# A change to a kernel

A Trainium2 kernel in raw Bass. Each change is traced through the code before it is run; then its result is given, and at the end why.

## The inputs

From the reference program:

~~~python
kernel_name = 'mk_gnn_preln_d1_gnn_r8_3833f6'
~~~

The reference program's inputs, by name, type and shape:

~~~text
x: float32 [12500, 160]
src: int32 [200000]
dst: int32 [200000]
edge_attr_4: float32 [200000, 4]
edge_attr_64: float32 [200000, 64]
node_vec1: float32 [12500, 1]
L0_gnn_lin1_ws: float32 [64, 64]
L0_gnn_lin1_wv: float32 [32, 32]
L0_gnn_fc_w1: float32 [64, 64]
L0_gnn_fc_w2: float32 [64, 224]
L0_gnn_sc_ws: float32 [64, 96]
L0_gnn_sc_wv: float32 [32, 32]
L0_gnn_lin2_ws: float32 [96, 96]
L0_gnn_lin2_wv: float32 [128, 32]
~~~

## The kernel

This version passes the check below. Parts that the changes do not touch are left out, as marked.

~~~python
import math
from contextlib import ExitStack
import concourse.bass as bass
from concourse import mybir
F32 = mybir.dt.float32
I32 = mybir.dt.int32
F32R = mybir.dt.float32r
ALU = mybir.AluOpType
ACT = mybir.ActivationFunctionType
AX = mybir.AxisListType
P = 128
NODES, EDGES, FEAT = 12500, 200000, 160
NS, NV, HID, WNUM = 64, 32, 64, 224
VEC = 3 * NV
OUTS = 96
NODE_TILES = -(-NODES // P)
NODES_PAD = NODE_TILES * P
GROUP = 7
NODE_ITERS = NODE_TILES // (2 * GROUP)
assert NODE_ITERS * 2 * GROUP == NODE_TILES
TILES_W = 3
SLOTS = 64
STEP_TILES = 2 * TILES_W
PAIRS = STEP_TILES // 2
STEPS = -(-EDGES // (STEP_TILES * P))
STEPS += STEPS % 2
ITERS = STEPS // 2
TILES = (STEPS + 1) * STEP_TILES
WINDOWS = 2 * (STEPS + 1)
ACC_COLS = NODES_PAD + SLOTS
PASSES = -(-NODES // SLOTS)
M_A, M_C, M_FZ, M_DX, M_DY, M_B, M_DZ, M_FX, M_FY, MSG = 0, 64, 160, 192, 224, 256, 320, 352, 384, 416
MSG_ROW = M_DX + 2 * (M_FY - M_DX)
W_AB, W_C, W_F, W_D = 0, 128, 160, 192
TURNED_AT = (0, 192, 96)
B_ROW = (32, 0, 64)
CROSS = ((0, 0, 2, -1), (0, 96, 1, 1), (1, 64, 0, -1), (1, 96, 2, 1), (2, 0, 1, -1), (2, 32, 0, 1))
HALF = 160
BANK = 512
WARM_UP = 5
SC_S = 1.0 / math.sqrt(64.0)
SC_V = 1.0 / math.sqrt(32.0)
LIN2 = 0.25 / math.sqrt(HID)
LIN2_S = LIN2 / math.sqrt(96.0)
LIN2_V = LIN2 / math.sqrt(128.0)
def build(nc, x, a_t, src_t, dst_t, ea_t, es_t, lin1_ws, lin1_wv, fc_w1, fc_w2, sc_ws, sc_wv,
          lin2_ws, lin2_wv, y):
    table = nc.dram_tensor("h_table", (NODES_PAD, FEAT), F32, kind="Internal").ap()
    ctx = ExitStack()
    with ctx:
        def sb(name, shape, dt=F32):
            return ctx.enter_context(nc.sbuf_tensor(name, shape, dt))
        k = dict(
            ident=sb("ident", [P, P]), iota=sb("iota", [P, SLOTS]),
            wv=sb("wv", [P, 4, OUTS]), ws=sb("ws", [P, 2, OUTS]),
            fc1=sb("fc1", [P, P]), fc2=sb("fc2", [P, 2, WNUM], F32R),
            l1s=sb("l1s", [NS, NS]), l1v=sb("l1v", [VEC, VEC]),
            scs=sb("scs", [NS, OUTS]), scv=sb("scv", [VEC, OUTS]),
            a=sb("a", [P, NODE_TILES]),
            src=sb("src_sb", [P, TILES], I32), ea=sb("ea", [P, TILES, 4]),
            rel=sb("rel", [P, TILES]),
            base=sb("base", [1, 2 + WINDOWS], I32), span=sb("span", [1, 1], I32),
            acc=sb("acc", [OUTS, 2, ACC_COLS]),
        )
        setup(nc, k, a_t, src_t, dst_t, ea_t, lin1_ws, lin1_wv, fc_w1, fc_w2, sc_ws, sc_wv,
              lin2_ws, lin2_wv)
        node_stage(nc, k, x, table)
        with ExitStack() as inner:
            bufs = edge_buffers(nc, inner)
            edge_pass(nc, k, bufs, table, es_t, "first")
            further_passes(nc, k, bufs, table, es_t)
        finish_stage(nc, k, x, y)
def setup(nc, k, a_t, src_t, dst_t, ea_t, lin1_ws, lin1_wv, fc_w1, fc_w2, sc_ws, sc_wv,
          lin2_ws, lin2_wv):
    chunks = [(c, min(P, WINDOWS - c)) for c in range(0, WINDOWS, P)]
    nch = len(chunks)
    with ExitStack() as ctx:
        def sb(name, shape, dt=F32):
            return ctx.enter_context(nc.sbuf_tensor(name, shape, dt))
        def sem(name):
            return ctx.enter_context(nc.semaphore(name))
# ... lines 82 to 90 left out
        turned = [ctx.enter_context(nc.psum_tensor(f"turned{n}", [P, nch, P], F32)) for n in range(2)]
        spread = ctx.enter_context(nc.psum_tensor("spread", [P, 2 * BANK], F32))
# ... lines 93 to 103 left out
        s_chain = sem("vector_chain")
        block = ctx.enter_context(nc.Block())
        loads = []
        @block.sync
        def _(sp):
            sp.dma_start(dst_i[:, :], dst_t).then_inc(s_dst, 16)
            sp.wait_ge(s_zero, 4)
            wv, ws = k["wv"], k["ws"]
            to = [
                (k["fc1"][0:64, 0:64], fc_w1), (k["fc1"][64:128, 64:128], fc_w1),
                (fc2_in[0:64, :], fc_w2), (fc2_in[64:128, :], fc_w2),
                (k["l1s"][:, :], lin1_ws), (k["scs"][:, :], sc_ws),
                (ws[64:128, 0, :], lin2_ws[0:64, :]),
                (ws[32:64, 0, :], lin2_ws[64:96, :]), (ws[32:64, 1, :], lin2_ws[64:96, :]),
                (ws[64:96, 1, :], lin2_ws[64:96, :]),
            ]
            for c in range(3):
                d = slice(NV * c, NV * c + NV)
                to += [(k["l1v"][d, d], lin1_wv), (k["scv"][d, d], sc_wv)]
                at = B_ROW[c]
                to += [(wv[at:at + 64, c, d], lin2_wv[0:64, :]),
                       (wv[NV + NV * c:2 * NV + NV * c, 3, d], lin2_wv[64:96, :])]
            to += [(wv[row:row + NV, c, NV * i:NV * i + NV], lin2_wv[96:128, :]) for c, row, i, _ in CROSS]
            for dst, of in to:
                sp.dma_start(dst, of).then_inc(s_w, 16)
            loads.append(len(to))
            sp.wait_ge(s_tab, 48)
        @block.scalar
        def _(act):
            act.dma_start(k["src"][:, :], src_t).then_inc(s_tab, 16)
            act.dma_start(k["ea"][:, :, :], ea_t).then_inc(s_tab, 16)
            act.dma_start(k["a"][:, :], a_t).then_inc(s_tab, 16)
        @block.gpsimd
        def _(pool):
            pool.memset(k["ident"][:, :], 0.0).then_inc(s_ident, 1)
            pool.wait_ge(s_ident, 1)
            pool.affine_select(out=k["ident"][:, :], in_=k["ident"][:, :], compare_op=ALU.not_equal,
                               fill=1.0, base=0, pattern=[[-1, P]], channel_multiplier=1)\
                .then_inc(s_ident, 1)
            pool.iota(k["iota"][:, :], pattern=[[1, SLOTS]], base=0, channel_multiplier=0,
                      allow_small_or_imprecise_dtypes=True).then_inc(s_ident, 1)
            pool.memset(ones[:, :], 1.0).then_inc(s_ident, 1)
            pool.memset(k["acc"][:, :, NODES_PAD:ACC_COLS], 0.0).then_inc(s_ident, 1)
        @block.vector
        def _(dve):
            for t in ("wv", "ws"):
                dve.memset(k[t][:, :, :], 0.0).then_inc(s_zero, 1)
            dve.memset(k["fc1"][:, :], 0.0).then_inc(s_zero, 1)
            dve.memset(k["l1v"][:, :], 0.0)
            dve.memset(k["scv"][:, :], 0.0).then_inc(s_zero, 1)
            dve.memset(ends[:, :, :], 0.0).then_inc(s_chain, 1)
            dve.wait_ge(s_dst, 16)
            dve.tensor_copy(k["rel"][:, :], dst_i[:, :]).then_inc(s_chain, 1)
            dve.wait_ge(s_chain, 2)
            by_window = k["rel"][:, :].rearrange("p (w t) -> p w t", t=TILES_W)
            dve.tensor_reduce(least[:, :], by_window, axis=AX.X, op=ALU.min).then_inc(s_ends, 1)
            dve.tensor_reduce(most[:, :], by_window, axis=AX.X, op=ALU.max).then_inc(s_ends, 1)
            dve.wait_ge(s_turned, 2)
            for n, op in ((0, ALU.min), (1, ALU.max)):
                for j, (_, m) in enumerate(chunks):
                    dve.tensor_reduce(ends[0:m, n, j:j + 1], turned[n][0:m, j, :], axis=AX.X, op=op)\
                       .then_inc(s_chain, 1)
            dve.wait_ge(s_chain, 2 + 2 * nch)
            dve.wait_ge(s_ident, 3)
            for j in range(nch):
                last = dve.tensor_scalar(diag[:, j, :], k["ident"][:, :], ends[:, 0, j:j + 1], None, ALU.mult)
                last.then_inc(s_diag, 1)
            dve.tensor_sub(ends[:, 1, :], ends[:, 1, :], ends[:, 0, :]).then_inc(s_chain, 1)
            dve.wait_ge(s_chain, 3 + 2 * nch)
            dve.tensor_reduce(width[:, 0:1], ends[:, 1, :], axis=AX.X, op=ALU.max).then_inc(s_width, 1)
            dve.wait_ge(s_spread, 1)
            dve.tensor_copy(base_all[:, :], spread[:, 0:WINDOWS]).then_inc(s_chain, 1)
            dve.memset(k["base"][:, 0:2], NODES_PAD)
            dve.wait_ge(s_chain, 4 + 2 * nch)
            dve.tensor_copy(k["base"][:, 2:2 + WINDOWS], base_all[0:1, :])
            dve.tensor_tensor(by_window, by_window,
                              base_all[:, :].unsqueeze(2).broadcast_to([P, WINDOWS, TILES_W]),
                              ALU.subtract)
            dve.wait_ge(s_wturned, 1)
            dve.tensor_reduce(width[0:1, 1:2], spread[0:1, 2 * BANK - P:2 * BANK], axis=AX.X, op=ALU.max)\
               .then_inc(s_chain, 1)
            dve.wait_ge(s_chain, 5 + 2 * nch)
            dve.tensor_copy(k["span"][:, :], width[0:1, 1:2])
            dve.wait_ge(s_w, 16 * loads[0])
            dve.tensor_scalar_mul(k["l1s"][:, :], k["l1s"][:, :], SC_S)
            dve.tensor_scalar_mul(k["l1v"][:, :], k["l1v"][:, :], SC_V)
            dve.tensor_scalar_mul(k["scs"][:, :], k["scs"][:, :], SC_S)
            dve.tensor_scalar_mul(k["scv"][:, :], k["scv"][:, :], SC_V)
            wv, ws = k["wv"], k["ws"]
            dve.tensor_scalar_mul(ws[:, :, :], ws[:, :, :], LIN2_S).then_inc(s_chain, 1)
            dve.tensor_scalar_mul(wv[:, :, :], wv[:, :, :], LIN2_V).then_inc(s_chain, 1)
            dve.wait_ge(s_chain, 7 + 2 * nch)
            dve.tensor_scalar_mul(ws[32:64, :, :], ws[32:64, :, :], 1.0 / math.sqrt(3.0))
            dve.tensor_scalar_mul(ws[64:96, 1, :], ws[64:96, 1, :], 1.0 / math.sqrt(3.0))
            for c, row, i, sign in CROSS:
                w = wv[row:row + NV, c, NV * i:NV * i + NV]
                dve.tensor_scalar_mul(w, w, sign / math.sqrt(2.0))
            dve.tensor_copy(k["fc2"][:, 0, :], fc2_in[:, :]).then_inc(s_chain, 1)
            dve.wait_ge(s_chain, 8 + 2 * nch)
            dve.tensor_sub(k["fc2"][:, 1, :], fc2_in[:, :], k["fc2"][:, 0, :].bitcast(F32))
        @block.tensor
        def _(pe):
            pe.wait_ge(s_ident, 2)
            for n, ends_of in enumerate((least, most)):
                pe.wait_ge(s_ends, n + 1)
                for j, (c, m) in enumerate(chunks):
                    last = pe.transpose(turned[n][0:m, j, :], ends_of[:, c:c + m], k["ident"][:, :])
                last.then_inc(s_turned, 1)
            pe.wait_ge(s_ident, 4)
            pe.wait_ge(s_diag, nch)
            for j, (c, m) in enumerate(chunks):
                last = pe.matmul(spread[:, c:c + m], ones[:, :], diag[:, j, 0:m], start=True, stop=True)
            last.then_inc(s_spread, 1)
            pe.wait_ge(s_width, 1)
            pe.wait_ge(s_chain, 4 + 2 * nch)
            pe.transpose(spread[0:1, 2 * BANK - P:2 * BANK], width[:, 0:1], k["ident"][:, :])\
              .then_inc(s_wturned, 1)
def warm_up(pe, k, ps):
    for _ in range(WARM_UP):
        pe.matmul(ps[:, :], k["ident"][:, :], k["rel"][:, 0:BANK], start=True, stop=True)
def node_stage(nc, k, x, table):
    TURN = 2 * GROUP
    chunks = [(0, 4), (4, 7), (7, 11), (11, 14)]
    assert chunks[-1][1] == TURN
    x_v = x.rearrange("(t p) f -> p t f", p=P)
    table_v = table.rearrange("(t p) f -> p t f", p=P)
    with ExitStack() as ctx:
        def sb(name, shape, dt=F32):
            return ctx.enter_context(nc.sbuf_tensor(name, shape, dt))
        def sem(name):
            return ctx.enter_context(nc.semaphore(name))
        def pb(name):
            return [ctx.enter_context(nc.psum_tensor(f"{name}{n}", [P, BANK], F32)) for n in range(2)]
        xin = sb("xin", [P, TURN, FEAT])
        stats = sb("stats", [P, TURN, 6])
        mv = sb("mv", [P, TURN, 2])
        std = sb("std", [P, TURN])
        rstd = sb("rstd", [P, TURN])
        warm = sb("sqrt_table_loaded", [1, 1])
        shift = sb("shift", [P, TURN])
        h = sb("h", [P, TURN, FEAT])
        hts = sb("hts", [NS, 2, P])
        htv = sb("htv", [VEC, 2, P])
        rows = sb("rows", [P, TURN, FEAT])
        ps_ts, ps_tv = pb("scalars_turned"), pb("vectors_turned")
        ps_r, ps_s = pb("node_rows"), pb("node_self")
        x_in = [sem(f"x_in{c}") for c in range(len(chunks))]
        stats_ok = sem("stats_ready")
        stats_seen = sem("stats_seen")
        mv_ok = sem("mean_var_ready")
        var_ok = sem("var_ready")
        std_ok = sem("std_ready")
        rstd_ok = sem("rstd_ready")
        shift_ok = sem("shift_ready")
        h_ok = sem("h_ready")
        turned = sem("h_turned")
        hts_ok, htv_ok = sem("hT_scalars_ready"), sem("hT_vectors_ready")
        lin_ok = sem("linear1_done")
        rows_ok = sem("rows_ready")
        self_ok = sem("self_kept")
        out_done = [sem(f"rows_out{g}") for g in range(2)]
        rows_free = [sem(f"rows_free{g}") for g in range(2)]
        block = ctx.enter_context(nc.Block())
        def turns(engine, body):
            with engine.Fori(0, NODE_ITERS - 1) as i:
                body(i, 2 * TURN)
            body(NODE_ITERS - 1, TURN)
        def load(sp, turn, c):
            lo, hi = chunks[c]
            sp.dma_start(xin[:, lo:hi, :], x_v[:, bass.ds(turn * TURN + lo, hi - lo), :]).then_inc(x_in[c], 16)
        @block.sync
        def _(sp):
            for c in range(len(chunks)):
                load(sp, 0, c)
            with sp.Fori(0, NODE_ITERS - 1) as i:
                for c in range(len(chunks)):
                    sp.wait_ge(h_ok, i * TURN + chunks[c][1])
                    load(sp, i + 1, c)
        @block.gpsimd
        def _(pool):
            def store(i, g):
                pool.wait_ge(rows_ok, i * TURN + (g + 1) * GROUP + 2)
                pool.dma_start(table_v[:, bass.ds(i * TURN + g * GROUP, GROUP), :],
                               rows[:, g * GROUP:(g + 1) * GROUP, :]).then_inc(out_done[g], 16)
            for g in range(2):
                pool.sem_inc(rows_free[g], 1)
            store(0, 0)
            with pool.Fori(0, NODE_ITERS - 1) as i:
                for g in range(2):
                    store(i + g, 1 - g)
                    pool.wait_ge(out_done[g], 16 * i + 16)
                    pool.sem_inc(rows_free[g], 1)
            store(NODE_ITERS - 1, 1)
            for g in range(2):
                pool.wait_ge(out_done[g], 16 * NODE_ITERS)
        @block.vector
        def _(dve):
            def stat(i, t):
                for c, (lo, _) in enumerate(chunks):
                    if t % TURN == lo:
                        dve.wait_ge(x_in[c], 16 * (i + t // TURN) + 16)
                dve.bn_stats(stats[:, t % TURN, :], xin[:, t % TURN, :]).then_inc(stats_ok, 1)
            def mean_var(i, t):
                dve.wait_ge(stats_ok, i * TURN + t + GROUP)
                dve.sem_inc(stats_seen, 1)
                for n in range(t, t + GROUP):
                    dve.bn_aggr(mv[:, n % TURN, :], stats[:, n % TURN, :]).then_inc(mv_ok, 1)
                grp = slice(t % TURN, t % TURN + GROUP)
                dve.wait_ge(mv_ok, i * TURN + t + GROUP)
                dve.tensor_scalar_add(std[:, grp], mv[:, grp, 1], 1e-5).then_inc(var_ok, 1)
            def normal(i, t):
                grp = slice(t % TURN, t % TURN + GROUP)
                dve.wait_ge(std_ok, 2 * i + t // GROUP + 1)
                dve.reciprocal(rstd[:, grp], std[:, grp]).then_inc(rstd_ok, 1)
                dve.wait_ge(rstd_ok, 2 * i + t // GROUP + 1)
                dve.scalar_tensor_tensor(out=shift[:, grp], in0=mv[:, grp, 0], scalar=-1.0,
                                         in1=rstd[:, grp], op0=ALU.mult, op1=ALU.mult)\
                   .then_inc(shift_ok, 1)
            def row(i, t):
                if t % GROUP == 0:
                    dve.wait_ge(rows_free[t // GROUP], i + 1)
                dve.wait_ge(lin_ok, i * TURN + t + 1)
                dve.tensor_scalar(rows[:, t, :], ps_r[t % 2][:, 0:FEAT],
                                  k["a"][:, bass.ds(i * TURN + t, 1)], None, ALU.mult)\
                   .then_inc(rows_ok, 1)
            def body(i, until):
                for t in range(TURN):
                    dve.wait_ge(turned, i * TURN + t + 1)
                    dve.tensor_copy(hts[:, t % 2, :], ps_ts[t % 2][0:NS, 0:P]).then_inc(hts_ok, 1)
                    if t:
                        row(i, t - 1)
                    half = t // GROUP * GROUP + GROUP
                    if half < until:
                        at = t % GROUP
                        for n in ((0, 1), (2, 3), (4, 5, 6))[at] if at < 3 else ():
                            stat(i, half + n)
                        if at == 3:
                            mean_var(i, half)
                        if at == 4:
                            normal(i, half)
                row(i, TURN - 1)
            dve.sem_inc(rows_ok, 2)
            for t in range(GROUP):
                stat(0, t)
            mean_var(0, 0)
            normal(0, 0)
            turns(dve, body)
        @block.scalar
        def _(act):
            def relu(i, t):
                if t % GROUP == 0:
                    act.wait_ge(shift_ok, 2 * i + t // GROUP + 1)
                n = t % TURN
                act.activation(h[:, n, :], xin[:, n, :], ACT.Relu, bias=shift[:, n:n + 1],
                               scale=rstd[:, n:n + 1]).then_inc(h_ok, 1)
            def keep(i, t):
                act.wait_ge(lin_ok, i * TURN + t + 1)
                act.activation(k["acc"][:, :, bass.ds((i * TURN + t) * P, P)],
                               ps_s[t % 2][0:OUTS, 0:2 * P].rearrange("p (a n) -> p a n", a=2),
                               ACT.Copy).then_inc(self_ok, 1)
            def root(i, t):
                grp = slice(t % TURN, t % TURN + GROUP)
                act.wait_ge(var_ok, 2 * i + t // GROUP + 1)
                act.activation(std[:, grp], std[:, grp], ACT.Sqrt).then_inc(std_ok, 1)
            def body(i, until):
                act.activation(warm[:, :], k["ident"][0:1, 0:1], ACT.Sqrt)
                for t in range(TURN):
                    act.wait_ge(turned, i * TURN + t + 1)
                    act.activation(htv[:, t % 2, :], ps_tv[t % 2][0:VEC, 0:P], ACT.Copy).then_inc(htv_ok, 1)
                    if t + 2 < until:
                        relu(i, t + 2)
                    if t:
                        keep(i, t - 1)
                    half = t // GROUP * GROUP + GROUP
                    if half < until and t % GROUP == 3:
                        root(i, half)
                keep(i, TURN - 1)
            act.sem_inc(self_ok, 2)
            root(0, 0)
            relu(0, 0)
            relu(0, 1)
            turns(act, body)
        @block.tensor
        def _(pe):
            def turn(i, t):
                pe.wait_ge(h_ok, i * TURN + t + 1)
                pe.transpose(ps_tv[t % 2][0:VEC, 0:P], h[:, t % TURN, NS:FEAT], k["ident"][:, :])
                pe.transpose(ps_ts[t % 2][0:NS, 0:P], h[:, t % TURN, 0:NS], k["ident"][:, :])\
                  .then_inc(turned, 1)
            def body(i, until):
                for t in range(TURN):
                    if t + 1 < until:
                        turn(i, t + 1)
                    hs, hv = hts[:, t % 2, :], htv[:, t % 2, :]
                    pe.wait_ge(rows_ok, i * TURN + t + 1)
                    pe.wait_ge(hts_ok, i * TURN + t + 1)
                    pe.matmul(ps_r[t % 2][:, 0:NS], hs, k["l1s"][:, :], start=True, stop=True)
                    pe.wait_ge(htv_ok, i * TURN + t + 1)
                    pe.matmul(ps_r[t % 2][:, NS:FEAT], hv, k["l1v"][:, :], start=True, stop=True)
                    pe.wait_ge(self_ok, i * TURN + t + 1)
                    pe.matmul(ps_s[t % 2][0:OUTS, 0:P], k["scv"][:, :], hv, start=True, stop=True)
                    pe.matmul(ps_s[t % 2][0:OUTS, P:2 * P], k["scs"][:, :], hs, start=True, stop=True)\
                      .then_inc(lin_ok, 1)
            warm_up(pe, k, ps_r[0])
            turn(0, 0)
            turns(pe, body)
def edge_buffers(nc, ctx):
    def sb(name, shape, dt=F32):
        return ctx.enter_context(nc.sbuf_tensor(name, shape, dt))
    def pb(name, banks=1):
        return ctx.enter_context(nc.psum_tensor(name, [P, banks * BANK], F32))
    def sem(name):
        return ctx.enter_context(nc.semaphore(name))
# ... lines 417 to 443 left out
EDGE_SEMS = ("zeroed", "est_in", "idx_ok", "gathers_begun", "rows_in", "hid_mm", "hid_ok",
             "split_ok", "w_mm", "hot_ok", "s_ok", "s_act_ok", "msg_ok", "sum_mm", "sum_ok", "turn_mm", "turn_ok", "out_mm", "out_added")
def edge_pass(nc, k, b, table, es_t, name):
    with ExitStack() as ctx:
        block = ctx.enter_context(nc.Block(name=f"edges_{name}"))
        def load_scalars(sp, step, u):
            sp.dma_start(b["est"][:, u, :], es_t[bass.ds(step, 1), :, :].rearrange("s p e -> p (s e)"))\
              .then_inc(b["est_in"][u], 16)
        @block.sync
        def _(sp):
            for u in range(2):
                load_scalars(sp, u, u)
            with sp.Fori(0, ITERS - 1) as i:
                for u in range(2):
                    sp.wait_ge(b["hid_mm"], 2 * i + u + 1)
                    load_scalars(sp, 2 * i + 2 + u, u)
            sp.wait_ge(b["hid_mm"], STEPS - 1)
            load_scalars(sp, STEPS, 0)
            sp.wait_ge(b["est_in"][0], 16 * (ITERS + 1))
        @block.gpsimd
        def _(pool):
            pool.memset(b["zeros"][:, :], 0.0).then_inc(b["zeroed"], 1)
            def gather(step, u, nth):
                pool.tensor_copy(b["idx"][:, u, :], k["src"][:, bass.ds(step * STEP_TILES, STEP_TILES)])\
                    .then_inc(b["idx_ok"], 1)
                pool.wait_ge(b["idx_ok"], nth)
                pool.sem_inc(b["gathers_begun"], 1)
                for t in range(STEP_TILES):
                    pool.indirect_dma_start(
                        b["rows"][:, u, t, :], None, table[:, :],
                        bass.IndirectOffsetOnAxis(ap=b["idx"][:, u, t:t + 1], axis=0))\
                        .then_inc(b["rows_in"][u], 16)
            for u in range(2):
                gather(u, u, u + 1)
            with pool.Fori(0, ITERS - 1) as i:
                for u in range(2):
                    pool.wait_ge(b["msg_ok"], (2 * i + u) * PAIRS + PAIRS)
                    gather(2 * i + 2 + u, u, 2 * i + u + 3)
            for u in range(2):
                pool.wait_ge(b["rows_in"][u], ITERS * 16 * STEP_TILES)
        @block.scalar
        def _(act):
            def hidden(u, n):
                act.wait_ge(b["hid_mm"], n)
                scale = 1.0 / math.sqrt(64.0)
                ps = b["hid_ps"][:, 0:PAIRS * P]
                act.activation(b["hid2"][0:64, u, 0, :], ps[0:64, :], ACT.Silu, scale=scale)
                act.activation(b["hid2"][64:128, u, 1, :], ps[64:128, :], ACT.Silu, scale=scale)
                act.activation(b["hid"][:, u, :], ps, ACT.Silu, scale=scale).then_inc(b["hid_ok"], 1)
            def copy_sums(half, window):
                act.wait_ge(b["sum_mm"], window + 1)
                act.activation(b["sums"][:, half, :], b["sum_ps"][half][:, 0:2 * HALF], ACT.Copy)\
                   .then_inc(b["sum_ok"], 1)
            def copy_turned(half, flush):
                act.wait_ge(b["turn_mm"], flush)
                act.activation(b["turned"][:, half, :, :],
                               b["turn_ps"][:, 0:3 * P].rearrange("p (a n) -> p a n", a=3), ACT.Copy)\
                   .then_inc(b["turn_ok"], 1)
            def weigh(step, u):
                act.wait_ge(b["hot_ok"], step + 1)
                for t in range(STEP_TILES - 2, STEP_TILES):
                    for c in range(4):
                        last = act.activation(
                            b["s"][:, u, t, c, :], b["hot"][:, t, :], ACT.Copy,
                            scale=k["ea"][:, bass.ds(step * STEP_TILES + t, 1), c])
                last.then_inc(b["s_act_ok"], 1)
            act.wait_ge(b["zeroed"], 1)
            act.activation(b["turned"][:, 0, :, :],
                           b["zeros"][:, :].rearrange("p (a n) -> p a n", a=3), ACT.Copy)\
               .then_inc(b["turn_ok"], 1)
            act.activation(b["sums"][:, 1, :], b["zeros"][:, 0:2 * HALF], ACT.Copy)\
               .then_inc(b["sum_ok"], 1)
            hidden(0, 1)
            weigh(0, 0)
            with act.Fori(0, ITERS) as i:
                for u in range(2):
                    step = 2 * i + u
                    hidden(1 - u, step + 2)
                    copy_turned(1, 2 * step + 1)
                    copy_sums(0, 2 * step)
                    weigh(step + 1, 1 - u)
                    copy_turned(0, 2 * step + 2)
                    copy_sums(1, 2 * step + 1)
            copy_turned(1, 2 * STEPS + 1)
        @block.vector
        def _(dve):
            def onehots(step):
                dve.tensor_tensor(
                    b["hot"][:, :, :],
                    k["iota"][:, :].unsqueeze(1).broadcast_to([P, STEP_TILES, SLOTS]),
                    k["rel"][:, bass.ds(step * STEP_TILES, STEP_TILES)].unsqueeze(2)
                    .broadcast_to([P, STEP_TILES, SLOTS]), ALU.is_equal).then_inc(b["hot_ok"], 1)
            def weigh(step, u, p):
                dve.wait_ge(b["hot_ok"], step + 1)
                dve.tensor_tensor(
                    b["s"][:, u, 2 * p:2 * p + 2, :, :],
                    b["hot"][:, 2 * p:2 * p + 2, :].unsqueeze(2).broadcast_to([P, 2, 4, SLOTS]),
                    k["ea"][:, bass.ds(step * STEP_TILES + 2 * p, 2), :].unsqueeze(3)
                    .broadcast_to([P, 2, 4, SLOTS]), ALU.mult).then_inc(b["s_ok"], 1)
            def messages(u, p, pair):
                dve.wait_ge(b["w_mm"], pair + 1)
# ... lines 545 to 547 left out
                def blocks(v, at, count, stride, width):
                    near = v[:, :, at // stride * stride:at // stride * stride + count * stride]
                    off = at % stride
                    return near.rearrange("p t (k c) -> p t k c", k=count)[:, :, :, off:off + width]
# ... lines 552 to 562 left out
            def split(u, nth):
                dve.wait_ge(b["hid_ok"], nth)
                for t, first, second in ((0, slice(0, 64), slice(64, 128)), (1, slice(64, 128), slice(0, 64))):
                    last = dve.tensor_sub(b["hid2"][second, u, t, :], b["hid"][first, u, :],
                                          b["hid2"][first, u, t, :].bitcast(F32))
                last.then_inc(b["split_ok"], 1)
            def add(half, base):
                a = k["acc"][:, :, bass.ds(base, SLOTS)]
                out = b["out_ps"][0:OUTS, 0:2 * P].rearrange("p (a n) -> p a n", a=2)
                dve.tensor_tensor(a, a, out[:, :, half * SLOTS:(half + 1) * SLOTS], ALU.add)\
                   .then_inc(b["out_added"], 1)
            def bases(first, n):
                return nc.values_load_multi_w_load_instructions(
                    k["base"][0:1, bass.ds(first, n)], engines=(mybir.EngineType.DVE,), min_val=0,
                    max_val=NODES_PAD, skip_runtime_bounds_check_because="least dst, or the pad")[1]
# ... lines 578 to 607 left out
        def _(pe):
            def hidden(u, nth):
                pe.wait_ge(b["est_in"][u], 16 * nth)
                pe.matmul(b["hid_ps"][:, 0:PAIRS * P], k["fc1"][:, :], b["est"][:, u, :],
                          start=True, stop=True).then_inc(b["hid_mm"], 1)
            def weights(u, p):
                for t in range(2):
                    for part in range(2):
                        last = pe.matmul(b["w_ps"][p][:, t * WNUM:(t + 1) * WNUM],
                                         b["hid2"][:, u, t, p * P:(p + 1) * P], k["fc2"][:, part, :],
                                         start=part == 0, stop=part == 1)
                last.then_inc(b["w_mm"], 1)
            def sum_tile(u, t):
                first, end = t % TILES_W == 0, t % TILES_W == TILES_W - 1
                ps = b["sum_ps"][t // TILES_W]
                m = b["msg"][:, t // 2, t % 2, :]
                s0, sx, sy, sz = (b["s"][:, u, t, c, :] for c in range(4))
                dx_fy = m[:, M_DX:].rearrange("p (k c) -> p k c", k=2)[:, :, 0:NV]
                lo, hi = ps[0:64, :], ps[64:128, :]
                for out, lhs, rhs, start, stop in (
                    (lo[:, HALF:2 * HALF], s0, m[:, M_A:M_A + HALF], first, end),
                    (hi[:, HALF:2 * HALF], sz, m[:, M_FZ:M_FZ + HALF], first, end),
                    (lo[:, 0:HALF], sx, m[:, M_DY:M_DY + HALF], False, end),
                    (hi[:, 0:3 * NV], sy, m[:, M_B:M_B + 3 * NV], False, end),
                    (hi[:, 3 * NV:HALF], sy, dx_fy, False, end),
                ):
                    last = pe.matmul(out, lhs, rhs, start=start, stop=stop, skip_group_check=True)
                return last
            def turn(half):
                sums = b["sums"][:, half, :]
                for n, c in enumerate(TURNED_AT):
                    last = pe.transpose(b["turn_ps"][:, n * P:(n + 1) * P], sums[:, c:c + P], k["ident"][:, :])
                last.then_inc(b["turn_mm"], 1)
            def linear2():
                def piece(n, half):
                    return b["turned"][:, :, n, half * SLOTS:(half + 1) * SLOTS]
                out = b["out_ps"][0:OUTS, :]
                wv, ws = k["wv"], k["ws"]
                vec = [(wv[:, 0, :], piece(0, 0)), (wv[:, 1, :], piece(0, 1)),
                       (wv[:, 3, :], piece(1, 0)), (wv[:, 2, :], piece(1, 1))]
                sca = [(ws[:, 0, :], piece(2, 0)), (ws[:, 1, :], piece(2, 1))]
                for n, (w, r) in enumerate(vec):
                    pe.matmul(out[:, 0:P], w, r, start=n == 0, stop=n == len(vec) - 1)
                for n, (w, r) in enumerate(sca):
                    last = pe.matmul(out[:, P:2 * P], w, r, start=n == 0, stop=n == len(sca) - 1)
                last.then_inc(b["out_mm"], 1)
            hidden(0, 1)
            pe.wait_ge(b["split_ok"], 1)
            weights(0, 0)
            weights(0, 1)
            with pe.Fori(0, ITERS) as i:
                for u in range(2):
                    step = 2 * i + u
# ... lines 661 to 664 left out
                    pe.wait_ge(b["sum_ok"], 2 * step + 1)
                    turn(1)
                    sum_tile(u, 1)
                    weights(u, 2)
# ... lines 669 to 678 left out
                    pe.wait_ge(b["sum_ok"], 2 * step + 2)
                    turn(0)
                    sum_tile(u, 5).then_inc(b["sum_mm"], 1)
                    weights(1 - u, 1)
            pe.wait_ge(b["turn_ok"], 2 * STEPS + 1)
            pe.wait_ge(b["sum_ok"], 2 * STEPS + 1)
            turn(1)
            pe.wait_ge(b["turn_ok"], 2 * STEPS + 2)
            pe.wait_ge(b["out_added"], 2 * STEPS)
            linear2()
def further_passes(nc, k, b, table, es_t):
    def widest():
        return nc.values_load(k["span"][0:1, 0:1], min_val=0, max_val=NODES - 1,
                              skip_runtime_bounds_check_because="a difference of two dst")
    with nc.If(widest() >= SLOTS):
        with nc.Fori(1, PASSES):
            with nc.If(widest() >= SLOTS):
                nc.all_engine_barrier()
                with ExitStack() as ctx:
                    block = ctx.enter_context(nc.Block(name="move_windows"))
                    @block.vector
                    def _(dve):
                        dve.tensor_scalar_add(k["rel"][:, :], k["rel"][:, :], -float(SLOTS))
                        dve.tensor_scalar_add(k["span"][:, :], k["span"][:, :], -float(SLOTS))
                        dve.tensor_scalar(k["base"][:, :], k["base"][:, :], float(SLOTS), float(NODES_PAD),
                                          ALU.add, ALU.min)
                    @block.gpsimd
                    def _(pool):
                        for s in b["rows_in"]:
                            pool.dma_reset(range(s.num, s.num + 1))
                        for name in EDGE_SEMS:
                            sems = b[name] if isinstance(b[name], list) else [b[name]]
                            for s in sems:
                                pool.sem_clear(s)
                edge_pass(nc, k, b, table, es_t, "further")
def finish_stage(nc, k, x, y):
    TURN = 2 * GROUP
    x_v = x.rearrange("(t p) f -> p t f", p=P)
    y_v = y.rearrange("(t p) f -> p t f", p=P)
    with ExitStack() as ctx:
        def sb(name, shape, dt=F32):
            return ctx.enter_context(nc.sbuf_tensor(name, shape, dt))
        def sem(name):
            return ctx.enter_context(nc.semaphore(name))
        xin = sb("x_again", [P, TURN, FEAT])
        part = sb("acc_part", [OUTS, 2, 2, P])
        sig = sb("sigmoid", [P, 2, OUTS])
        gated = sb("gated", [P, 2, FEAT])
        out = sb("out_rows", [P, TURN, FEAT])
        ps = [ctx.enter_context(nc.psum_tensor(f"pre_ps{n}", [P, BANK], F32)) for n in range(2)]
        x_in = [sem(f"x_again_in{g}") for g in range(2)]
        part_ok = sem("part_ready")
        pre_ok = sem("pre_ready")
        sig_ok = sem("sigmoid_ready")
        gated_ok = sem("gated_ready")
        rows_ok = sem("out_rows_ready")
        out_done = [sem(f"out_done{g}") for g in range(2)]
        block = ctx.enter_context(nc.Block())
        def load(sp, turn, g):
            sp.dma_start(xin[:, g * GROUP:(g + 1) * GROUP, :],
                         x_v[:, bass.ds(turn * TURN + g * GROUP, GROUP), :]).then_inc(x_in[g], 16)
        @block.sync
        def _(sp):
            for g in range(2):
                load(sp, 0, g)
            with sp.Fori(0, NODE_ITERS - 1) as i:
                for g in range(2):
                    sp.wait_ge(rows_ok, i * TURN + (g + 1) * GROUP)
                    load(sp, i + 1, g)
        @block.gpsimd
        def _(pool):
            with pool.Fori(0, NODE_ITERS) as i:
                for g in range(2):
                    pool.wait_ge(rows_ok, i * TURN + (g + 1) * GROUP)
                    pool.dma_start(y_v[:, bass.ds(i * TURN + g * GROUP, GROUP), :],
                                   out[:, g * GROUP:(g + 1) * GROUP, :]).then_inc(out_done[g], 16)
            for g in range(2):
                pool.wait_ge(out_done[g], 16 * NODE_ITERS)
        @block.scalar
        def _(act):
            with act.Fori(0, NODE_ITERS) as i:
                def part_of(t):
                    act.activation(part[:, t % 2, :, :], k["acc"][:, :, bass.ds((i * TURN + t) * P, P)],
                                   ACT.Copy).then_inc(part_ok, 1)
                part_of(0)
                for t in range(TURN):
                    if t + 1 < TURN:
                        if t >= 1:
                            act.wait_ge(pre_ok, i * TURN + t)
                        part_of(t + 1)
                    act.wait_ge(pre_ok, i * TURN + t + 1)
                    if t >= 2:
                        act.wait_ge(gated_ok, i * TURN + t - 1)
                    act.activation(sig[:, t % 2, :], ps[t % 2][:, OUTS:2 * OUTS], ACT.Sigmoid,
                                   scale=k["a"][:, bass.ds(i * TURN + t, 1)]).then_inc(sig_ok, 1)
                act.wait_ge(gated_ok, i * TURN + TURN)
        @block.tensor
        def _(pe):
            with pe.Fori(0, NODE_ITERS) as i:
                for t in range(TURN):
                    pe.wait_ge(part_ok, i * TURN + t + 1)
                    if t >= 2:
                        pe.wait_ge(gated_ok, i * TURN + t - 1)
                    for n in range(2):
                        last = pe.transpose(ps[t % 2][:, n * OUTS:(n + 1) * OUTS], part[:, t % 2, n, :],
                                            k["ident"][0:OUTS, 0:OUTS])
                    last.then_inc(pre_ok, 1)
                pe.wait_ge(gated_ok, i * TURN + TURN)
        @block.vector
        def _(dve):
            with dve.Fori(0, NODE_ITERS) as i:
                for t in range(TURN):
                    if t % GROUP == 0:
                        dve.wait_ge(x_in[t // GROUP], 16 * i + 16)
                    a = k["a"][:, bass.ds(i * TURN + t, 1)]
                    dve.wait_ge(sig_ok, i * TURN + t + 1)
                    dve.scalar_tensor_tensor(out=gated[:, t % 2, 0:NS], in0=ps[t % 2][:, OUTS:OUTS + NS],
                                             scalar=a, in1=sig[:, t % 2, 0:NS], op0=ALU.mult, op1=ALU.mult)
                    dve.scalar_tensor_tensor(
                        out=gated[:, t % 2, NS:FEAT].rearrange("p (i c) -> p i c", i=3),
                        in0=ps[t % 2][:, 0:VEC].rearrange("p (i c) -> p i c", i=3), scalar=a,
                        in1=sig[:, t % 2, NS:OUTS].unsqueeze(1).broadcast_to([P, 3, NV]),
                        op0=ALU.mult, op1=ALU.mult).then_inc(gated_ok, 1)
                    dve.wait_ge(gated_ok, i * TURN + t + 1)
                    dve.tensor_add(out[:, t, :], gated[:, t % 2, :], xin[:, t, :]).then_inc(rows_ok, 1)
                dve.wait_ge(out_done[0], 16 * i + 16)
                dve.wait_ge(out_done[1], 16 * i + 16)
def kernel(x, src, dst, edge_attr_4, edge_attr_64, node_vec1, L0_gnn_lin1_ws, L0_gnn_lin1_wv,
           L0_gnn_fc_w1, L0_gnn_fc_w2, L0_gnn_sc_ws, L0_gnn_sc_wv, L0_gnn_lin2_ws, L0_gnn_lin2_wv):
    import numpy as np
    import concourse.bacc as bacc
    from concourse.bass_utils import run_bass_kernel_spmd
    x = np.asarray(x)
    nodes = np.zeros((NODES_PAD, FEAT), np.float32)
    nodes[:NODES, :NS] = x[:, :NS]
    nodes[:NODES, NS:] = x[:, NS:].reshape(NODES, NV, 3).transpose(0, 2, 1).reshape(NODES, VEC)
    attr = np.zeros((NODES_PAD,), np.float32)
    attr[:NODES] = np.asarray(node_vec1)[:, 0]
    more = TILES * P - EDGES
    tiled = lambda v: np.ascontiguousarray(v.reshape(TILES, P).T)
    scalars = np.zeros((STEPS + 1, PAIRS, 2, P, NS), np.float32)
    scalars.reshape(-1, NS)[:EDGES] = np.asarray(edge_attr_64)
    ea = np.pad(np.asarray(edge_attr_4), ((0, more), (0, 0)))
    arrays = dict(
        x=nodes, node_attr=np.ascontiguousarray(attr.reshape(NODE_TILES, P).T),
        src=tiled(np.pad(np.asarray(src), (0, more))),
        dst=tiled(np.pad(np.asarray(dst), (0, more), mode="edge")),
        edge_attr=np.ascontiguousarray(ea.reshape(TILES, P, 4).transpose(1, 0, 2)),
        edge_scalars=np.ascontiguousarray(scalars.transpose(0, 2, 4, 1, 3).reshape(STEPS + 1, P, PAIRS * P)),
        lin1_ws=L0_gnn_lin1_ws, lin1_wv=L0_gnn_lin1_wv, fc_w1=L0_gnn_fc_w1, fc_w2=L0_gnn_fc_w2,
        sc_ws=L0_gnn_sc_ws, sc_wv=L0_gnn_sc_wv, lin2_ws=L0_gnn_lin2_ws, lin2_wv=L0_gnn_lin2_wv)
    arrays = {f"in_{n}": np.ascontiguousarray(v) for n, v in arrays.items()}
    nc = bacc.Bacc("TRN2", target_bir_lowering=False, num_devices=1)
    args = [nc.dram_tensor(n, v.shape, mybir.dt.from_np(v.dtype), kind="ExternalInput").ap()
            for n, v in arrays.items()]
    args.append(nc.dram_tensor("y", (NODES_PAD, FEAT), F32, kind="ExternalOutput").ap())
    build(nc, *args)
    got = np.asarray(run_bass_kernel_spmd(nc, [arrays], core_ids=[0]).results[0]["y"])[:NODES]
    out = np.empty((NODES, FEAT), np.float32)
    out[:, :NS] = got[:, :NS]
    out[:, NS:] = got[:, NS:].reshape(NODES, 3, NV).transpose(0, 2, 1).reshape(NODES, VEC)
    return out
~~~

## The check

Each version is built for the chip and then run in the instruction-level simulator with its race detector on. The run must end, and the outputs must be finite and agree with the reference within bounds. A version can fail by a data race, a semaphore race, a deadlock, NaN or inf, wrong values, a read of memory that it has not written, or a refusal by the build. The simulator fills memory that was never written with NaN and refuses most reads of bytes that still belong to an earlier tile. The race detector takes semaphore waits and drains, with what follows from them, as order. Queue order serves between TensorE's matmuls and transposes, except in the row-tile case below; on another engine it does not order a compute instruction's write after an earlier compute instruction's read, whatever the distance. It also counts as data races, when nothing orders them, two engines on one PSUM bank and 32-partition quadrant, reads included; two matmuls from different row tiles of one tiling mode into one bank and quadrant; and two Pool instructions in which different Q7 cores both read or both write the same 16 partitions, the cores being counted from each operand's start partition. A wait on an engine's compute instruction covers its earlier compute instructions. Most reads of SBUF or PSUM bytes last written under another tensor's name are refused, padding included.

## Change 1, to the kernel above

~~~diff
--- before.py
+++ after.py
@@ -18,6 +18,7 @@
 GROUP = 7
 NODE_ITERS = NODE_TILES // (2 * GROUP)
 assert NODE_ITERS * 2 * GROUP == NODE_TILES
+LOADS = ((0, 4), (4, 7), (7, 11), (11, 14))
 TILES_W = 3
 SLOTS = 64
 STEP_TILES = 2 * TILES_W
@@ -223,8 +224,6 @@
         pe.matmul(ps[:, :], k["ident"][:, :], k["rel"][:, 0:BANK], start=True, stop=True)
 def node_stage(nc, k, x, table):
     TURN = 2 * GROUP
-    chunks = [(0, 4), (4, 7), (7, 11), (11, 14)]
-    assert chunks[-1][1] == TURN
     x_v = x.rearrange("(t p) f -> p t f", p=P)
     table_v = table.rearrange("(t p) f -> p t f", p=P)
     with ExitStack() as ctx:
@@ -247,7 +246,7 @@
         rows = sb("rows", [P, TURN, FEAT])
         ps_ts, ps_tv = pb("scalars_turned"), pb("vectors_turned")
         ps_r, ps_s = pb("node_rows"), pb("node_self")
-        x_in = [sem(f"x_in{c}") for c in range(len(chunks))]
+        x_in = [sem(f"x_in{c}") for c in range(len(LOADS))]
         stats_ok = sem("stats_ready")
         stats_seen = sem("stats_seen")
         mv_ok = sem("mean_var_ready")
@@ -269,15 +268,15 @@
                 body(i, 2 * TURN)
             body(NODE_ITERS - 1, TURN)
         def load(sp, turn, c):
-            lo, hi = chunks[c]
+            lo, hi = LOADS[c]
             sp.dma_start(xin[:, lo:hi, :], x_v[:, bass.ds(turn * TURN + lo, hi - lo), :]).then_inc(x_in[c], 16)
         @block.sync
         def _(sp):
-            for c in range(len(chunks)):
+            for c in range(len(LOADS)):
                 load(sp, 0, c)
             with sp.Fori(0, NODE_ITERS - 1) as i:
-                for c in range(len(chunks)):
-                    sp.wait_ge(h_ok, i * TURN + chunks[c][1])
+                for c in range(len(LOADS)):
+                    sp.wait_ge(h_ok, i * TURN + LOADS[c][1])
                     load(sp, i + 1, c)
         @block.gpsimd
         def _(pool):
@@ -287,19 +286,15 @@
                                rows[:, g * GROUP:(g + 1) * GROUP, :]).then_inc(out_done[g], 16)
             for g in range(2):
                 pool.sem_inc(rows_free[g], 1)
-            store(0, 0)
-            with pool.Fori(0, NODE_ITERS - 1) as i:
+            with pool.Fori(0, NODE_ITERS) as i:
                 for g in range(2):
-                    store(i + g, 1 - g)
+                    store(i, g)
                     pool.wait_ge(out_done[g], 16 * i + 16)
                     pool.sem_inc(rows_free[g], 1)
-            store(NODE_ITERS - 1, 1)
-            for g in range(2):
-                pool.wait_ge(out_done[g], 16 * NODE_ITERS)
         @block.vector
         def _(dve):
             def stat(i, t):
-                for c, (lo, _) in enumerate(chunks):
+                for c, (lo, _) in enumerate(LOADS):
                     if t % TURN == lo:
                         dve.wait_ge(x_in[c], 16 * (i + t // TURN) + 16)
                 dve.bn_stats(stats[:, t % TURN, :], xin[:, t % TURN, :]).then_inc(stats_ok, 1)
@@ -721,88 +716,98 @@
         def sem(name):
             return ctx.enter_context(nc.semaphore(name))
         xin = sb("x_again", [P, TURN, FEAT])
-        part = sb("acc_part", [OUTS, 2, 2, P])
-        sig = sb("sigmoid", [P, 2, OUTS])
-        gated = sb("gated", [P, 2, FEAT])
+        part = sb("acc_part", [OUTS, GROUP, 2, P])
+        sig = sb("sigmoid", [P, GROUP, OUTS])
         out = sb("out_rows", [P, TURN, FEAT])
-        ps = [ctx.enter_context(nc.psum_tensor(f"pre_ps{n}", [P, BANK], F32)) for n in range(2)]
-        x_in = [sem(f"x_again_in{g}") for g in range(2)]
+        ps = [ctx.enter_context(nc.psum_tensor(f"pre_ps{n}", [P, BANK], F32)) for n in range(GROUP)]
+        x_in = [sem(f"x_again_in{c}") for c in range(len(LOADS))]
         part_ok = sem("part_ready")
         pre_ok = sem("pre_ready")
         sig_ok = sem("sigmoid_ready")
         gated_ok = sem("gated_ready")
         rows_ok = sem("out_rows_ready")
         out_done = [sem(f"out_done{g}") for g in range(2)]
+        rows_free = [sem(f"out_rows_free{g}") for g in range(2)]
         block = ctx.enter_context(nc.Block())
-        def load(sp, turn, g):
-            sp.dma_start(xin[:, g * GROUP:(g + 1) * GROUP, :],
-                         x_v[:, bass.ds(turn * TURN + g * GROUP, GROUP), :]).then_inc(x_in[g], 16)
+        def load(sp, turn, c):
+            lo, hi = LOADS[c]
+            sp.dma_start(xin[:, lo:hi, :], x_v[:, bass.ds(turn * TURN + lo, hi - lo), :]).then_inc(x_in[c], 16)
         @block.sync
         def _(sp):
-            for g in range(2):
-                load(sp, 0, g)
+            for c in range(len(LOADS)):
+                load(sp, 0, c)
             with sp.Fori(0, NODE_ITERS - 1) as i:
-                for g in range(2):
-                    sp.wait_ge(rows_ok, i * TURN + (g + 1) * GROUP)
-                    load(sp, i + 1, g)
+                for c, (_, hi) in enumerate(LOADS):
+                    sp.wait_ge(rows_ok, i * TURN + hi)
+                    load(sp, i + 1, c)
         @block.gpsimd
         def _(pool):
+            def store(i, g):
+                pool.wait_ge(rows_ok, i * TURN + (g + 1) * GROUP)
+                pool.dma_start(y_v[:, bass.ds(i * TURN + g * GROUP, GROUP), :],
+                               out[:, g * GROUP:(g + 1) * GROUP, :]).then_inc(out_done[g], 16)
+            for g in range(2):
+                pool.sem_inc(rows_free[g], 1)
             with pool.Fori(0, NODE_ITERS) as i:
                 for g in range(2):
-                    pool.wait_ge(rows_ok, i * TURN + (g + 1) * GROUP)
-                    pool.dma_start(y_v[:, bass.ds(i * TURN + g * GROUP, GROUP), :],
-                                   out[:, g * GROUP:(g + 1) * GROUP, :]).then_inc(out_done[g], 16)
-            for g in range(2):
-                pool.wait_ge(out_done[g], 16 * NODE_ITERS)
+                    store(i, g)
+                    pool.wait_ge(out_done[g], 16 * i + 16)
+                    pool.sem_inc(rows_free[g], 1)
         @block.scalar
         def _(act):
-            with act.Fori(0, NODE_ITERS) as i:
-                def part_of(t):
-                    act.activation(part[:, t % 2, :, :], k["acc"][:, :, bass.ds((i * TURN + t) * P, P)],
-                                   ACT.Copy).then_inc(part_ok, 1)
-                part_of(0)
+            def part_of(i, t):
+                act.activation(part[:, t % GROUP, :, :], k["acc"][:, :, bass.ds((i * TURN + t) * P, P)],
+                               ACT.Copy).then_inc(part_ok, 1)
+            def body(i, until):
                 for t in range(TURN):
-                    if t + 1 < TURN:
-                        if t >= 1:
-                            act.wait_ge(pre_ok, i * TURN + t)
-                        part_of(t + 1)
                     act.wait_ge(pre_ok, i * TURN + t + 1)
-                    if t >= 2:
-                        act.wait_ge(gated_ok, i * TURN + t - 1)
-                    act.activation(sig[:, t % 2, :], ps[t % 2][:, OUTS:2 * OUTS], ACT.Sigmoid,
+                    act.activation(sig[:, t % GROUP, :], ps[t % GROUP][:, OUTS:2 * OUTS], ACT.Sigmoid,
                                    scale=k["a"][:, bass.ds(i * TURN + t, 1)]).then_inc(sig_ok, 1)
-                act.wait_ge(gated_ok, i * TURN + TURN)
+                    if t + 3 < until:
+                        part_of(i, t + 3)
+            for t in range(3):
+                part_of(0, t)
+            with act.Fori(0, NODE_ITERS - 1) as i:
+                body(i, 2 * TURN)
+            body(NODE_ITERS - 1, TURN)
         @block.tensor
         def _(pe):
             with pe.Fori(0, NODE_ITERS) as i:
                 for t in range(TURN):
                     pe.wait_ge(part_ok, i * TURN + t + 1)
-                    if t >= 2:
-                        pe.wait_ge(gated_ok, i * TURN + t - 1)
+                    pe.wait_ge(gated_ok, i * TURN + t + 1)
                     for n in range(2):
-                        last = pe.transpose(ps[t % 2][:, n * OUTS:(n + 1) * OUTS], part[:, t % 2, n, :],
-                                            k["ident"][0:OUTS, 0:OUTS])
+                        last = pe.transpose(ps[t % GROUP][:, n * OUTS:(n + 1) * OUTS],
+                                            part[:, t % GROUP, n, :], k["ident"][0:OUTS, 0:OUTS])
                     last.then_inc(pre_ok, 1)
-                pe.wait_ge(gated_ok, i * TURN + TURN)
         @block.vector
         def _(dve):
+            def gate(i, t):
+                if t % GROUP == 0:
+                    dve.wait_ge(rows_free[t // GROUP], i + 1)
+                a = k["a"][:, bass.ds(i * TURN + t, 1)]
+                n = t % GROUP
+                dve.wait_ge(sig_ok, i * TURN + t + 1)
+                dve.scalar_tensor_tensor(out=out[:, t, 0:NS], in0=ps[n][:, OUTS:OUTS + NS],
+                                         scalar=a, in1=sig[:, n, 0:NS], op0=ALU.mult, op1=ALU.mult)
+                dve.scalar_tensor_tensor(
+                    out=out[:, t, NS:FEAT].rearrange("p (i c) -> p i c", i=3),
+                    in0=ps[n][:, 0:VEC].rearrange("p (i c) -> p i c", i=3), scalar=a,
+                    in1=sig[:, n, NS:OUTS].unsqueeze(1).broadcast_to([P, 3, NV]),
+                    op0=ALU.mult, op1=ALU.mult).then_inc(gated_ok, 1)
+            def add_x(i, t):
+                for c, (lo, _) in enumerate(LOADS):
+                    if t == lo:
+                        dve.wait_ge(x_in[c], 16 * i + 16)
+                dve.wait_ge(gated_ok, i * TURN + t + 1 + GROUP)
+                dve.tensor_add(out[:, t, :], out[:, t, :], xin[:, t, :]).then_inc(rows_ok, 1)
+            dve.sem_inc(gated_ok, GROUP)
             with dve.Fori(0, NODE_ITERS) as i:
                 for t in range(TURN):
-                    if t % GROUP == 0:
-                        dve.wait_ge(x_in[t // GROUP], 16 * i + 16)
-                    a = k["a"][:, bass.ds(i * TURN + t, 1)]
-                    dve.wait_ge(sig_ok, i * TURN + t + 1)
-                    dve.scalar_tensor_tensor(out=gated[:, t % 2, 0:NS], in0=ps[t % 2][:, OUTS:OUTS + NS],
-                                             scalar=a, in1=sig[:, t % 2, 0:NS], op0=ALU.mult, op1=ALU.mult)
-                    dve.scalar_tensor_tensor(
-                        out=gated[:, t % 2, NS:FEAT].rearrange("p (i c) -> p i c", i=3),
-                        in0=ps[t % 2][:, 0:VEC].rearrange("p (i c) -> p i c", i=3), scalar=a,
-                        in1=sig[:, t % 2, NS:OUTS].unsqueeze(1).broadcast_to([P, 3, NV]),
-                        op0=ALU.mult, op1=ALU.mult).then_inc(gated_ok, 1)
-                    dve.wait_ge(gated_ok, i * TURN + t + 1)
-                    dve.tensor_add(out[:, t, :], gated[:, t % 2, :], xin[:, t, :]).then_inc(rows_ok, 1)
-                dve.wait_ge(out_done[0], 16 * i + 16)
-                dve.wait_ge(out_done[1], 16 * i + 16)
+                    gate(i, t)
+                    if t:
+                        add_x(i, t - 1)
+                add_x(i, TURN - 1)
 def kernel(x, src, dst, edge_attr_4, edge_attr_64, node_vec1, L0_gnn_lin1_ws, L0_gnn_lin1_wv,
            L0_gnn_fc_w1, L0_gnn_fc_w2, L0_gnn_sc_ws, L0_gnn_sc_wv, L0_gnn_lin2_ws, L0_gnn_lin2_wv):
     import numpy as np
~~~

### Trace

1. The diff, in order.
 - Constants: `LOADS` replaces the local `chunks` with the same four pairs, and the assert goes.
 - Node stage `x_in`, `load`, sync loop and `stat`: renamed uses only.
 - Node stage gpsimd: the order `store(0,0)`, `store(i+g,1-g)`, `store(6,1)` becomes `store(i,0)`, `store(i,1)` over 7 trips. The final `out_done` waits move into the loop. Semaphores `rows_ok`, `out_done`, `rows_free`.
 - Finish stage buffers: `part` and `sig` go from 2 to 7 slots, `gated` goes, `ps` becomes 7 banks, `x_in` four semaphores, `rows_free` new.
 - Finish sync: four loads per turn, behind `rows_ok`.
 - Finish gpsimd: `store`, with `rows_free` given after `out_done`.
 - Finish scalar: parts run three tiles ahead; waits on `gated_ok` go.
 - Finish tensor: waits `gated_ok` at every tile; the end wait goes.
 - Finish vector: `gate` writes `out`, `add_x` adds in place one tile later; the `out_done` waits go.

2. Constants: NODE_TILES is 98, TURN 14, NODE_ITERS 7. `LOADS` covers 0 to 14 without a gap, so the dropped assert hid nothing.

3. Node stores. Can the new order starve the vector queue? Trip 0: `store(0,0)` waits `rows_ok` >= 9, that is seven rows plus the initial 2. Then `out_done[0]` >= 16, and `rows_free[0]` becomes 2. `store(0,1)` waits 16. Row (1,0) waits `rows_free[0]` >= 2, which needs only turn 0's first seven rows. Row (1,7) waits `rows_free[1]` >= 2, which needs turn 0's last seven. Middle trip i=3: `store(3,0)` waits 51, and the rows needed wait for stores of turn 2 only. Last trip i=6: waits 93 and 100, the latter being 98+2. Every wait points backward. The last in-loop waits are `out_done` >= 112 = 16*7 for both groups, so the table has landed before the block ends. One DMA per `out_done[g]` is in flight at a time.

4. Space. PSUM: 7 tensors of [128, 512] fp32 are seven 2 KiB banks of the 8; the edge buffers close with `inner`. SBUF: `part` 7168 B, `sig` 2688 B, `xin` and `out` 8960 B each, 27776 B. The persistent tensors are led by `acc` at 100864 B and `ea` at 25248 B and reach about 148 KB, so the sum is about 176 KB against roughly 208 KiB usable. It fits.

5. PE start-up. Does the first transpose hang on `gated_ok` >= 1? `dve.sem_inc(gated_ok, GROUP)` runs ahead of the DVE loop with nothing before it, giving 7. Tiles 0 to 6 wait 1 to 7 and pass on that alone. Tile 7 waits 8, so gate(0) must be done. The 7 cannot be confused with gate increments: it precedes them on the same sequencer, and gate(0) depends on PE having passed the wait of 1.

6. Bank reuse. For tile n, PE writes `ps[n % 7]` after `gated_ok` >= n+1, which is gate(n-7) finished. That gate waited `sig_ok` for its tile, so ACT's sigmoid read of the same bank is also finished. The slot indices agree across turns since 14 is a multiple of 7. Within one tile, ACT reads after `pre_ok` n+1 and DVE after `sig_ok` n+1, so ACT and DVE never share a bank and quadrant at once, a pairing that the Trainium skill's PSUM page counts as a collision even for two reads. Closed.

7. `part` slots. `part_of(i, t + 3)` writes slot (n+3)%7 following the wait `pre_ok` >= n+1; the former tenant is tile n-4, whose transposes signalled `pre_ok` at n-3. Closed. Count: 3 primed, six bodies of 14, and a last body of 11 (t+3 < 14) give 98. In bodies 0 to 5, t+3 reaches 16, so tile 5*14+16 = 86 at most: in bounds. PE tile n needs part n, made after `pre_ok` n-2: backward, no cycle.

8. `sig` slots. ACT no longer waits on `gated_ok`; can sigmoid n overwrite what gate(n-7) still reads? ACT waits `pre_ok` >= n+1; PE raised that after waiting for gate(n-7). The order follows through PE, for the last trip as well as for tile 7.

9. `out` rows. gate writes `out[:, t]` that add_x of the previous turn read, and DVE queue order does not order a write after a read. At t = 0 and 7 gate waits `rows_free[g]` >= i+1. For i=1, the value 2 comes after `out_done[0]` >= 16, whose DMA was issued after `rows_ok` >= 7, that is add_x 0 to 6 complete. The wait covers the whole group, and the DMA read too. Group 1 likewise with 14.

10. Does the one-tile delay of add_x close a cycle? add_x(i,6) comes after gate(i,7), which waits `rows_free[1]` >= i+1, given by store(i-1,1), whose `rows_ok` value i*14 was reached at the end of the previous turn. gate(i+1,0) comes after add_x(i,13) and needs store(i,0), value i*14+7, already reached. No cycle. Last store: 6*14+14 = 98, equal to all adds.

11. Read after write on DVE: `dve.wait_ge(gated_ok, i * TURN + t + 1 + GROUP)` is 8 for tile 0, gate(0) exactly. Only the second gate instruction increments, but a wait on it covers the first. The add in place uses matching access patterns. Each gate has one PSUM tensor input; `sig`, `a` and `xin` start at partition 0, so no quadrant mismatch arises.

12. `xin`: chunk c of turn i+1 loads after `rows_ok` >= i*14+hi, so adds through hi-1 are done; that add itself waited `x_in[c]` >= 16*i+16, so each semaphore holds one DMA in flight. Adds inside a chunk follow the wait at its `lo`. Last load is turn 6.

13. First reads: ACT fills 96 partitions of `part`, PE fills `ps` columns 0 to 191, read only there; `gate` fills all 160 columns of `out` before the add. Removed end waits: `y` is still covered by the in-loop `out_done` reaching 112 in both groups. build and setup are partly left out; the printed order of stages suffices.

14. No fault was found. The riskiest new access is ACT's write of `sig` with no direct wait on DVE; PE's `pe.wait_ge(gated_ok, i * TURN + t + 1)` ahead of `pre_ok` closes it. The forecast is that the version passes.

Verdict before the run: it passes the check (chance of passing: 94 in 100).

### Result

The version passed the check.

## Why change 1 passed

A near version deadlocked:

~~~text
DeadlockException: Deadlock detected!
simulate(): machine quiescent with 9 timeline(s) still parked — deadlock:
  Core 0: PL waits for DVE, DVE waits for PL.
  The program has branches, so an instruction said to be still to come may never run.
  Core 0: PL is stuck at I-3825 (FusedRegOps, just before kernel.py:751): out_rows_ready (Sem163) is 20 and must be >= 21. DVE I-3502 (TensorTensor, kernel.py:811) adds 1 on each pass of its loop, and DVE is stuck in that loop at I-3570; 13 more instructions would add to it.
[cut]
~~~

From that version to this one:

~~~diff
--- before.py
+++ after.py
@@ -287,13 +287,9 @@
             for g in range(2):
                 pool.sem_inc(rows_free[g], 1)
-            store(0, 0)
-            with pool.Fori(0, NODE_ITERS - 1) as i:
+            with pool.Fori(0, NODE_ITERS) as i:
                 for g in range(2):
-                    store(i + g, 1 - g)
+                    store(i, g)
                     pool.wait_ge(out_done[g], 16 * i + 16)
                     pool.sem_inc(rows_free[g], 1)
-            store(NODE_ITERS - 1, 1)
-            for g in range(2):
-                pool.wait_ge(out_done[g], 16 * NODE_ITERS)
         @block.vector
         def _(dve):
@@ -753,13 +749,9 @@
             for g in range(2):
                 pool.sem_inc(rows_free[g], 1)
-            store(0, 0)
-            with pool.Fori(0, NODE_ITERS - 1) as i:
+            with pool.Fori(0, NODE_ITERS) as i:
                 for g in range(2):
-                    store(i + g, 1 - g)
+                    store(i, g)
                     pool.wait_ge(out_done[g], 16 * i + 16)
                     pool.sem_inc(rows_free[g], 1)
-            store(NODE_ITERS - 1, 1)
-            for g in range(2):
-                pool.wait_ge(out_done[g], 16 * NODE_ITERS)
         @block.scalar
         def _(act):
~~~

The tightest place is the finish stage's DVE queue, where `gate(i, t)` runs before `add_x(i, t - 1)`. `gate(1, 7)` waits `rows_free[1]` >= 2 before `add_x(1, 6)` can raise `rows_ok` to 21. The release must therefore not need 21. Here `store(i, g)` precedes the release of its own group: `store(0, 1)` waits only `rows_ok` >= 14, reached when `add_x(0, 13)` ends turn 0. `out_done[1]` then reaches 16 and `rows_free[1]` becomes 2.

In the near version Pool ran `store(i + g, 1 - g)`. With i = 0, g = 1 that is `store(1, 0)`, which waits `rows_ok` >= 21 ahead of `pool.sem_inc(rows_free[1], 1)`. DVE had finished `add_x(1, 5)`, so the count was 14 + 6 = 20: the message's "is 20 and must be >= 21". The message names DVE and Pool waiting on each other; that DVE's wait is `gate(1, 7)` follows from the code.

The rule comes from the code: a queue runs in order, so a release must not sit behind a wait that needs the released work. In the earlier kernel's node stage the same rotated store was safe, because `row(1, 6)` is issued before the wait of `row(1, 7)`, so 23 is reached first.

On a chip. No chip run of this version is shown, and a pass in the simulator leaves that open.

The trace in hindsight. Step 10 decided it: it set `add_x(i, 6)` behind `gate(i, 7)`, found that the release needs only `rows_ok` = i*14, and closed the cycle. The near version's stop at 20 against 21 is that same cycle left open. Step 13's remark that `build` is partly left out is wrong, since `build` is printed whole. The recount agrees: 93 and 100 for the last node stores, 98 parts, 112 for `out_done`, 27776 B of finish-stage SBUF tensors. Step 4's fit and step 5's prefill of 7 are borne out by the build and the run. The parts left out are in `setup`, `edge_buffers` and `edge_pass`, and the stage order that step 13 uses is printed in `build`.

To carry over. When a consumer's work on one item is moved behind the first write of the next item, recount each buffer release at the group boundary: the release must not stand behind a wait that needs the item now delayed.
